# A change to a kernel

A Trainium2 kernel in raw Bass. Each change is traced through the code before it is run; then its result is given, and at the end why.

## The inputs

From the reference program:

~~~python
kernel_name = 'mk_decoder_postln_d1_seqx_r4_4ad5f7'
~~~

The reference program's inputs, by name, type and shape:

~~~text
x: float32 [16, 256, 256]
ctx_1024: float32 [16, 77, 256]
mask_BxSxS2_if1: int32 [16, 256, 77]
L0_attn_Wq: float32 [256, 1024]
L0_attn_Wk: float32 [256, 1024]
L0_attn_Wv: float32 [256, 1024]
L0_attn_Wo: float32 [1024, 256]
L0_attn_Wa: float32 [256, 16]
L0_attn_ba: float32 [16]
L0_xattn_Wq: float32 [256, 256]
L0_xattn_bq: float32 [256]
L0_xattn_Wk: float32 [256, 256]
L0_xattn_bk: float32 [256]
L0_xattn_Wv: float32 [256, 256]
L0_xattn_bv: float32 [256]
L0_xattn_Wo: float32 [256, 256]
L0_xattn_bo: float32 [256]
L0_ffn_router_w: float32 [8, 256]
L0_ffn_gate_w: float32 [8, 256, 512]
L0_ffn_gate_b: float32 [8, 512]
L0_ffn_up_w: float32 [8, 256, 512]
L0_ffn_up_b: float32 [8, 512]
L0_ffn_down_w: float32 [8, 512, 256]
L0_ffn_down_b: float32 [8, 256]
~~~

## The kernel

This version passes the check below. Parts that the changes do not touch are left out, as marked.

~~~python
from contextlib import ExitStack
import concourse.bass as bass
from concourse import mybir
F32 = mybir.dt.float32
F32R = mybir.dt.float32r
BF16 = mybir.dt.bfloat16
I32 = mybir.dt.int32
U32 = mybir.dt.uint32
ALU = mybir.AluOpType
ACT = mybir.ActivationFunctionType
AX = mybir.AxisListType
P = 128
# ... lines 13 to 17 left out
        self.B, self.N, self.D = x.shape
        self.NB = self.N // P
        self.KC = self.D // P
        self.H = 16
        self.DH = wq.shape[1] // self.H
        self.PAIRS = self.H // 2
        self.S2 = ctx.shape[1]
        self.E, _, self.FF = gate_w.shape
# ... lines 26 to 32 left out
class CrossInputs:
    def __init__(self, nc, sh, ctx, ctx_in, mask, wq, bq, wk, bk, wv, bv, wo, bo, router_w):
        D, KC, NB, S2, E = sh.D, sh.KC, sh.NB, sh.S2, sh.E
# ... lines 36 to 39 left out
        def sb(name, shape, dt=F32):
            return ctx.enter_context(nc.sbuf_tensor(name, shape, dt))
# ... lines 42 to 52 left out
        self.x1_stored, self.first_loaded = nc.alloc_semaphore("a_x1_stored"), nc.alloc_semaphore("b_first_loaded")
# ... lines 54 to 56 left out
        self.LOAD_PARTS = 3
        self.KC, self.D, self.E, self.ROWS, self.CB = KC, D, E, ROWS, CB
# ... lines 59 to 81 left out
    def keep(self, act, n, bank):
# ... lines 83 to 87 left out
        first = 2 * (n - 5) * P
        rows = P + self.block_rows(2 * (n - 5) + 1)
        return act.copy(self.ctxT[:, :, first:first + rows], bank.rearrange("p (k n) -> p k n", k=KC)[:, :, 0:rows])
    def load(self, sp, part):
        ctx_in, mask, wq, bq, wk, bk, wv, bv, wo, bo, router_w = self.sources
        KC, D, FULL, LEFT, loaded = self.KC, self.D, self.FULL, self.LEFT, self.loaded
# ... lines 94 to 114 left out
def linear_attention(nc, sh, cross, x, wq, wk, wv, wo, wa, ba, x1_dram, x1_bo_dram):
    B, N, D, H, DH, NB, KC, PAIRS = sh.B, sh.N, sh.D, sh.H, sh.DH, sh.NB, sh.KC, sh.PAIRS
    PW = H * DH
# ... lines 118 to 124 stand in the diff
        def sb(name, shape, dt=F32):
            return ctx.enter_context(nc.sbuf_tensor(name, shape, dt))
        def ps(name, shape, dt=F32):
            return ctx.enter_context(nc.psum_tensor(name, shape, dt))
        def sem(name):
            return sh.semaphore(nc, name)
# ... lines 131 to 134 left out
        wa_raw = sb("a_wa_raw", [P, KC, H])
        wa_hi, wa_lo = sb("a_wa_hi", [P, KC, H], F32R), sb("a_wa_lo", [P, KC, H], F32R)
# ... lines 137 to 170 stand in the diff
        small_loaded = sem("a_small_loaded")
        w_hi_done, w_hi_pool, w_lo_done = sem("a_w_hi_done"), sem("a_w_hi_pool"), sem("a_w_lo_done")
        wa_hi_done, wa_lo_done = sem("a_wa_hi_done"), sem("a_wa_lo_done")
        x_in_loaded, x_res_loaded, x1_stored = sem("a_x_in_loaded"), sem("a_x_res_loaded"), cross.x1_stored
        cross_turned, cross_kept, halves_step = sem("a_cross_turned"), sem("a_cross_kept"), sem("a_halves_step")
        pool_turns, vec_turns = sem("a_pool_turns"), sem("a_vec_turns")
        xT_made, x_hi_done, x_lo_done = sem("a_xT_made"), sem("a_x_hi_done"), sem("a_x_lo_done")
        z_made, z_kept, z_exp_done, dec_done = sem("a_z_made"), sem("a_z_kept"), sem("a_z_exp_done"), sem("a_dec_done")
        c_summed, c_stored = sem("a_c_summed"), sem("a_c_stored")
        c_turned, c_kept = sem("a_c_turned"), sem("a_c_kept")
        rows_loaded = [sem(f"a_rows_loaded{n}") for n in range(ROWS_AHEAD)]
# ... lines 182 to 190 stand in the diff
            sem("a_oT_done"), sem("a_oT_hi_done"), sem("a_oT_lo_done"), sem("a_y_added"))
        resid_done, ln_step, var_ready, rstd_step, x1_ready, x1_bo_ready = (
            sem("a_resid_done"), sem("a_ln_step"), sem("a_var_ready"), sem("a_rstd_step"), sem("a_x1_ready"), sem("a_x1_bo_ready"))
        block = ctx.enter_context(nc.Block())
        x_rows = x.rearrange("b (k p) d -> b p k d", p=P)
# ... lines 196 to 198 left out
            return w_raw[n % 2][:] if n < 3 else w_raw[n % 2][:].rearrange("p k (g n) -> p (k g) n", n=D)
# ... lines 200 to 206 stand in the diff
            return not isinstance(b, int) or 0 <= b + ahead < B
# ... lines 208 to 219 stand in the diff
            sp.dma_start(wa_raw[:], wa.rearrange("(k p) h -> p k h", p=P)).then_inc(small_loaded, 16)
# ... lines 221 to 225 left out
            def load_x(b):
# ... lines 227 to 234 stand in the diff
                sp.wait_ge(x1_bo_ready, b + 1)
                sp.dma_start(x1_bo_rows[b], x1_bo[:]).then_inc(x1_stored, 16)
# ... lines 237 to 239 left out
            def spread_c(b, g):
                n = b * PAIRS + g
# ... lines 242 to 267 stand in the diff
                        sp.wait_ge(x1_stored, 32)
                        sp.dma_start(cross.x_first[:], x1_rows[0]).then_inc(cross.first_loaded, 16)
# ... lines 270 to 279 stand in the diff
            pool.memset(ident[:], 0.0).then_inc(consts_step, 1)
            pool.wait_ge(consts_step, 1)
            pool.affine_select(out=ident[:], in_=ident[:], compare_op=ALU.not_equal, fill=1.0, base=0,
                               pattern=[[-1, P]], channel_multiplier=1).then_inc(ident_ready, 1)
            pool.memset(ones[:], 1.0).then_inc(consts_step, 1)
# ... lines 285 to 287 left out
            pool.memset(den_eps[:], EPS).then_inc(consts_ready, 1)
# ... lines 289 to 318 stand in the diff
            first_half = cross.first_half
            pool.memset(first_half[:], 1.0).then_inc(halves_step, 1)
            pool.wait_ge(halves_step, 1)
            pool.affine_select(out=first_half[:], in_=first_half[:], compare_op=ALU.is_ge, fill=0.0, base=0,
                               pattern=[[-32, P // 32]], channel_multiplier=1).then_inc(halves_step, 1)
            pool.wait_ge(halves_step, 2)
            pool.affine_select(out=first_half[:], in_=first_half[:], compare_op=ALU.is_ge, fill=0.0, base=15,
                               pattern=[[32, P // 32]], channel_multiplier=-1).then_inc(halves_step, 1)
        @block.scalar
        def _(act):
# ... lines 329 to 332 left out
            def x_hi(b):
                act.wait_ge(xT_made, b + 1)
# ... lines 335 to 381 stand in the diff
                act.activation(ln_var[:], mv[:, :, 1], ACT.Ln, bias=eps_col[:]).then_inc(rstd_step, 1)
# ... lines 383 to 407 stand in the diff
            act.wait_ge(small_loaded, 32)
# ... lines 409 to 412 left out
            for g in range(PAIRS):
                exp_qk(0, g, first_banks[g % 2])
                if g == 0:
                    log_decay(0)
# ... lines 417 to 426 stand in the diff
            for n in range(EARLY_TURNS):
                keep_cross(n)
            root(B - 1)
            for n in range(EARLY_TURNS, cross.turns()):
                keep_cross(n)
        @block.vector
        def _(vec):
# ... lines 434 to 440 left out
            def x_lo(b):
                vec.wait_ge(x_hi_done, b + 1)
                vec.tensor_tensor(xT_lo[:], ps_mix[:].rearrange("p (k n) -> p k n", k=KC), xT_hi[:].bitcast(F32),
                                  ALU.subtract).then_inc(x_lo_done, 1)
            def keep_z(b):
                vec.wait_ge(z_made, b + 1)
                vec.tensor_scalar(z_sb[:], zT_view, ba_shift[:, 0:1], Z_FLOOR, ALU.add, ALU.max).then_inc(z_kept, 1)
            def sum_decay(b):
                vec.wait_ge(dec_done, b + 1)
                vec.wait_ge(c_turned, b)
                vec.wait_ge(c_stored, 16 * b)
                vec.tensor_tensor_scan(cT[:], scan_ones[:], decT[:], 0.0, ALU.mult, ALU.add).then_inc(c_summed, 1)
# ... lines 453 to 483 stand in the diff
                vec.wait_ge(ln_step, NB * b + NB)
                vec.sem_inc(vec_turns, 1)
                for blk in range(NB):
                    last = vec.bn_aggr(mv[:, blk, :], stats[:, blk, :])
                last.then_inc(var_ready, 1)
            def scale_x1(b):
                vec.wait_ge(rstd_step, 2 * b + 2)
                vec.wait_ge(x1_stored, 32 * b)
                for blk in range(NB):
                    last = vec.tensor_scalar(x1[:, blk, :], resid[:, blk, :], mv[:, blk, 0:1], rstd[:, blk:blk + 1],
                                             ALU.subtract, ALU.mult)
                last.then_inc(x1_ready, 1)
                vec.wait_ge(x1_ready, b + 1)
                if isinstance(b, int) and b == 0:
                    vec.wait_ge(cross.bias_loaded, 32)
# ... lines 499 to 521 stand in the diff
            vec.wait_ge(wa_hi_done, 1)
            vec.tensor_tensor(wa_lo[:], wa_raw[:], wa_hi[:].bitcast(F32), ALU.subtract).then_inc(wa_lo_done, 1)
            vec.tensor_scalar(ba_shift[:], ba_col[:], DECAY_SHIFT, None, ALU.add).then_inc(wa_lo_done, 1)
            low_weights(1)
# ... lines 526 to 532 stand in the diff
                if g in (0, 4):
                    low_weights(2 + g // 4)
                if g == 4:
                    keep_c(0, 0)
            x_lo(1)
            all_sequences(vec, sequence)
            normalise(B - 1, PAIRS - 2)
            normalise(B - 1, PAIRS - 1)
            add_residual(B - 1)
            scale_x1(B - 1)
            vec.wait_ge(halves_step, 3)
            vec.tensor_reduce(cross.pair_mask[:, 0:1], cross.first_half[:], AX.X, ALU.add).then_inc(halves_step, 1)
            vec.wait_ge(halves_step, 4)
            vec.tensor_scalar(cross.pair_mask[:, 1:2], cross.pair_mask[:, 0:1], -1.0, 1.0, ALU.mult, ALU.add).then_inc(halves_step, 1)
            vec.wait_ge(halves_step, 5)
            for side in range(2):
                vec.tensor_scalar(cross.bk_masked[:, side, :], cross.bk_col[:], cross.pair_mask[:, side:side + 1], None, ALU.mult)
        @block.tensor
        def _(pe):
            def split_product(out, pairs):
                steps = [(lh, rh, ll, rl) for (lh, ll), (rh, rl) in pairs]
                todo = [p for lh, rh, ll, rl in steps for p in ((lh, rh), (lh, rl), (ll, rh))]
                for n, (l, r) in enumerate(todo):
                    mm = pe.matmul(out, l, r, start=(n == 0), stop=(n == len(todo) - 1))
# ... lines 557 to 563 stand in the diff
                                          x_in[:, blk, k * P:(k + 1) * P], ident[:])
                mm.then_inc(xT_made, 1)
            def project_qk(b, g, bank=ps_qk):
                pe.wait_ge(x_lo_done, b + 1)
                if bank is ps_qk and (not isinstance(b, int) or b):
                    pe.wait_ge(qk_kept, b * PAIRS + g)
                elif g >= 2:
                    pe.wait_ge(qk_kept, g - 1)
                cols = slice(g * P, (g + 1) * P)
                for n in range(2):
                    mm = split_product(bank[:, n, :], [
                        ((w_hi[n][:, k, cols], w_lo[n][:, k, cols]), (xT_hi[:, k, :], xT_lo[:, k, :]))
                        for k in range(KC)])
# ... lines 577 to 624 stand in the diff
                    pe.wait_ge(resid_done, b)
                pe.wait_ge(oT_lo_done, b * PAIRS + g + 1)
                for blk in range(NB):
                    rows = slice(blk * P, (blk + 1) * P)
                    for n, (l, r) in enumerate(((oT_hi[g % 2], wo_hi), (oT_hi[g % 2], wo_lo), (oT_lo[g % 2], wo_hi))):
                        mm = pe.matmul(ps_y[:, blk, :], l[:, rows], r[:, g, :], start=(g == 0 and blk == 0 and n == 0),
# ... lines 631 to 653 stand in the diff
            turn_x(0)
# ... lines 655 to 658 left out
            for g in range(PAIRS):
                project_qk(0, g, first_banks[g % 2])
                if g == 2:
                    turn_c(0)
                if 3 <= g <= VU + 2:
                    pe.wait_ge(w_lo_done, 3)
                    project_v(0, (g - 3) // NB, (g - 3) % NB)
# ... lines 666 to 674 stand in the diff
                cross.turn(pe, n, banks[n % len(banks)]).then_inc(cross_turned, 1)
# ... lines 676 to 681 stand in the diff
def cross_attention(nc, sh, cross, x1_dram, x1_bo_dram, mask, x2_dram, sum_dram, logits_all):
    B, N, D, H, NB, KC, S2, E = sh.B, sh.N, sh.D, sh.H, sh.NB, sh.KC, sh.S2, sh.E
    DK = D // H
# ... lines 685 to 688 left out
    PAD = 80
    HH = H // 2
    TILES = P // 32
# ... lines 692 to 699 left out
    with ExitStack() as ctx:
        def sb(name, shape, dt=F32):
            return ctx.enter_context(nc.sbuf_tensor(name, shape, dt))
        def ps(name, shape, dt=F32):
            return ctx.enter_context(nc.psum_tensor(name, shape, dt))
        def sem(name):
            return sh.semaphore(nc, name)
# ... lines 707 to 714 left out
        x_in, x_bo = sb("b_x_in", [P, NB, D]), sb("b_x_bo", [P, NB, D])
# ... lines 716 to 718 left out
        probs = [[sb(f"b_probs{n}_{blk}", [P, H, PAD]) for blk in range(NB)] for n in range(2)]
        top, den, rden = ([[sb(f"b_{x}{n}_{blk}", [P, H]) for blk in range(NB)] for n in range(2)]
                          for x in ("top", "den", "rden"))
        pT = [sb(f"b_pT{n}", [P, CHUNKS, N]) for n in range(2)]
        oT = sb("b_oT", [P, 2, N])
        resid = sb("b_resid", [P, NB, D])
# ... lines 725 to 730 left out
        ps_s = ps("b_ps_s", [P, TILES, 512])
        ps_t = ps("b_ps_t", [P, 2, 512])
        ps_m = ps("b_ps_m", [P, 2, N])
        ps_o = ps("b_ps_o", [P, 2, N])
# ... lines 735 to 747 left out
        pool_turns = sem("b_pool_turns")
        bias_ready = sem("b_bias_ready")
        xT_made, xT_kept, q_made, q_kept = sem("b_xT_made"), sem("b_xT_kept"), sem("b_q_made"), sem("b_q_kept")
        s_made, s_kept, top_done, shifted = sem("b_s_made"), sem("b_s_kept"), sem("b_top_done"), sem("b_shifted")
        exp_done, den_done, rden_done, p_normed = sem("b_exp_done"), sem("b_den_done"), sem("b_rden_done"), sem("b_p_normed")
        pT_made, pT_kept, o_made, oT_kept = sem("b_pT_made"), sem("b_pT_kept"), sem("b_o_made"), sem("b_oT_kept")
# ... lines 754 to 772 left out
        def has(b, ahead):
            return not isinstance(b, int) or 0 <= b + ahead < B
# ... lines 775 to 784 left out
            def load_x(b):
                if not isinstance(b, int) or b > 1:
                    sp.wait_ge(xT_made, b)
                sp.dma_start(x_in[:], x1_rows[b]).then_inc(x_in_loaded, 16)
# ... lines 789 to 791 left out
            def load_residual(b):
                sp.wait_ge(y_kept, b)
                sp.dma_start(x_bo[:], x1_bo_rows[b]).then_inc(x_bo_loaded, 16)
# ... lines 795 to 862 left out
            def weigh(b, par, blk):
                pool.wait_ge(rden_done, unit(b, blk) + 1)
                p = probs[par][blk][:, :, 0:S2]
                pool.tensor_tensor(p, p, over_keys(rden[par][blk]), ALU.mult).then_inc(p_normed, 1)
# ... lines 867 to 1014 left out
            def keep_v(j):
                vec.wait_ge(vv_made, j + 1)
                rows = block_rows(j)
                vec.tensor_tensor(v_rows[0:rows, j, :], ps_t[0:rows, (j + 1) % 2, 0:D], bv_rows[0:rows, :], ALU.add).then_inc(vv_kept, 1)
# ... lines 1019 to 1040 left out
            def add_residual(b):
                vec.wait_ge(x_bo_loaded, 16 * (b + 1))
                vec.wait_ge(y_made, b + 1)
                if has(b, -1):
                    vec.wait_ge(x2_ready, b)
                vec.tensor_tensor(resid[:], ps_o[:], x_bo[:], ALU.add).then_inc(y_kept, 1)
# ... lines 1047 to 1101 left out
            def project_v(j):
                rows = block_rows(j)
                if j == 1:
                    pe.wait_ge(k_four, 1)
                if j >= 2:
                    pe.wait_ge(vv_kept, j - 1)
                for k in range(KC):
                    mm = pe.matmul(ps_t[0:rows, (j + 1) % 2, 0:D], ctxT[:, k, j * P:j * P + rows], wvT[:, k, :],
                                   start=(k == 0), stop=(k == KC - 1))
                mm.then_inc(vv_made, 1)
# ... lines 1112 to 1277 left out
    E, D = sh.E, sh.D
    NBK, T, HALF, BIGS, TILES = plan.BLOCKS, plan.T, plan.HALF, plan.BIGS, plan.TILES
    with ExitStack() as ctx:
        def sb(name, shape, dt=F32):
            return ctx.enter_context(nc.sbuf_tensor(name, shape, dt))
        def sem(name):
            return sh.semaphore(nc, name)
        shifted, probs, rest = sb("r_shifted", [P, NBK, E]), sb("r_probs", [P, NBK, E]), sb("r_rest", [P, NBK, E])
# ... lines 1286 to 1295 left out
        before, ones = sb("r_before", [P, P], BF16), sb("r_ones", [P, P], BF16)
# ... lines 1297 to 1444 left out
    E, D, FF, KC = sh.E, sh.D, sh.FF, sh.KC
# ... lines 1446 to 1450 left out
    BATCHES = 2 * NBK // HOT
    with ExitStack() as ctx:
        def sb(name, shape, dt=F32):
            return ctx.enter_context(nc.sbuf_tensor(name, shape, dt))
        def ps(name, shape, dt=F32):
            return ctx.enter_context(nc.psum_tensor(name, shape, dt))
        def sem(name):
            return sh.semaphore(nc, name)
# ... lines 1459 to 1466 left out
        bias = [sb(f"e_bias{n}", [P, 2, FC]) for n in range(2)]
        dn_bias = [sb(f"e_dn_bias{n}", [P, D]) for n in range(2)]
        x_in = [sb(f"e_x_in{n}", [P, TB, D + META]) for n in range(2)]
# ... lines 1470 to 1484 left out
        ps_g, ps_u, ps_y = ([ps(f"e_ps_{x}{n}", [P, 512]) for n in range(2)] for x in "guy")
        rows_loaded, table_turned, table_ready = sem("e_rows_loaded"), sem("e_table_turned"), sem("e_table_ready")
        where_loaded, sp_turns, pool_turns = sem("e_where_loaded"), sem("e_sp_turns"), sem("e_pool_turns")
# ... lines 1488 to 1511 left out
        def has(t, ahead):
            return not isinstance(t, int) or 0 <= t + ahead < TILES
# ... lines 1514 to 1824 left out
    D, NBK = sh.D, plan.BLOCKS
# ... lines 1826 to 1830 left out
        def sb(name, shape, dt=F32):
            return ctx.enter_context(nc.sbuf_tensor(name, shape, dt))
        def sem(name):
            return sh.semaphore(nc, name)
        rows = [sb(f"f_rows{i}", [P, G, D]) for i in range(GROUPS)]
# ... lines 1836 to 1839 left out
        eps_ready, counted, var_ready, ln_done, rstd_ready, shift_ready = (
            sem("f_eps_ready"), sem("f_counted"), sem("f_var_ready"), sem("f_ln_done"), sem("f_rstd_ready"), sem("f_shift_ready"))
        act_done, vec_done, pool_done, stored = sem("f_act_done"), sem("f_vec_done"), sem("f_pool_done"), sem("f_stored")
        pool_turns, vec_turns = sem("f_pool_turns"), sem("f_vec_turns")
# ... lines 1844 to 1869 left out
            def normalise(i):
                vec.wait_ge(rstd_ready, i + 1)
                vec.scalar_tensor_tensor(shift[:, cols(i)], mv[:, cols(i), 0], -1.0, rstd[:, cols(i)], ALU.mult, ALU.mult)\
                    .then_inc(shift_ready, 1)
                n = i * G + ON_VEC
                vec.tensor_scalar(rows[i][:, ON_VEC, :], rows[i][:, ON_VEC, :], mv[:, n, 0:1], rstd[:, n:n + 1],
                                  ALU.subtract, ALU.mult).then_inc(vec_done, 1)
# ... lines 1877 to 1890 left out
            def normalise(i):
                act.wait_ge(shift_ready, i + 1)
                for j in ON_ACT:
                    n = i * G + j
                    ins = act.activation(rows[i][:, j, :], rows[i][:, j, :], ACT.Identity, bias=shift[:, n:n + 1], scale=rstd[:, n:n + 1])
                ins.then_inc(act_done, 1)
# ... lines 1897 to 1919 left out
        def sb(name, shape, dt=F32):
            return ctx.enter_context(nc.sbuf_tensor(name, shape, dt))
# ... lines 1922 to 1926 left out
        cross = CrossInputs(nc, sh, ctx, ctx_1024, mask, xWq, xbq, xWk, xbk, xWv, xbv, xWo, xbo, router_w)
# ... lines 1928 to 1952 left out
~~~

## The check

Each version is built for the chip and then run in the instruction-level simulator with its race detector on. The run must end, and the outputs must be finite and agree with the reference within bounds. A version can fail by a data race, a semaphore race, a deadlock, NaN or inf, wrong values, a read of memory that it has not written, or a refusal by the build. The simulator fills memory that was never written with NaN and refuses most reads of bytes that still belong to an earlier tile. The race detector takes semaphore waits and drains, with what follows from them, as order. Queue order serves between TensorE's matmuls and transposes, except in the row-tile case below; on another engine it does not order a compute instruction's write after an earlier compute instruction's read, whatever the distance. It also counts as data races, when nothing orders them, two engines on one PSUM bank and 32-partition quadrant, reads included; two matmuls from different row tiles of one tiling mode into one bank and quadrant; and two Pool instructions in which different Q7 cores both read or both write the same 16 partitions, the cores being counted from each operand's start partition. A wait on an engine's compute instruction covers its earlier compute instructions. Most reads of SBUF or PSUM bytes last written under another tensor's name are refused, padding included.

## Change 1, to the kernel above

~~~diff
--- before.py
+++ after.py
@@ -118,7 +118,7 @@
     HALF = PW // 2
     HEADS_HALF = HALF // DH
     VU = 2 * NB
-    TRI = N + P
+    BATCHES = PAIRS // 2
     ROWS_AHEAD = 4
     DECAY_SHIFT, EPS, Z_FLOOR = 2.0, 1e-6, -80.0
     with ExitStack() as ctx:
@@ -137,34 +137,33 @@
         ba_col, ba_shift = sb("a_ba_col", [H, 1]), sb("a_ba_shift", [H, 1])
         ident = cross.ident
         ones, scan_ones = sb("a_ones", [P, DH]), sb("a_scan_ones", [H, N])
-        x_in, x_res = sb("a_x_in", [P, NB, D]), sb("a_x_res", [P, NB, D])
+        x_in, resid = sb("a_x_in", [P, NB, D]), sb("a_resid", [P, NB, D])
         xT_hi, xT_lo = sb("a_xT_hi", [P, KC, N], F32R), sb("a_xT_lo", [P, KC, N], F32R)
-        z_sb, z_exp, decT = sb("a_z", [H, N]), sb("a_z_exp", [H, N]), sb("a_decT", [H, N])
+        z_sb, decT = sb("a_z", [H, N]), sb("a_decT", [H, N])
         cT = sb("a_cT", [H, N])
         c_col = [sb(f"a_c_col{n}", [P, NB, H]) for n in range(2)]
         c_rows = [sb(f"a_c_rows{n}", [P, 2, N]) for n in range(ROWS_AHEAD)]
         c_dram = nc.dram_tensor("a_c_scratch", [B, H, N], F32).ap()
-        qk_exp, qk_relu = ([sb(f"a_qk_{x}{n}", [P, 2, N]) for n in range(2)] for x in ("exp", "relu"))
+        x1, x1_bo = sb("a_x1", [P, NB, D]), sb("a_x1_bo", [P, NB, D])
+        qk_exp, qk_relu = [sb("a_qk_exp", [P, 2, N]), x1], [sb("a_qk_relu", [P, 2, N]), x1_bo]
         qk = [sb(f"a_qk{g}", [P, 2, N]) for g in range(PAIRS)]
         values = [sb(f"a_values{n}", [P, NB, H, DH]) for n in range(2)]
-        decay = [sb(f"a_decay{h}", [P, TRI]) for h in range(2)]
-        probs, key_sum = sb("a_probs", [P, 2, TRI]), sb("a_key_sum", [P, 2, P])
-        ln_den, rden = sb("a_ln_den", [P, N]), [sb(f"a_rden{n}", [P, N]) for n in range(2)]
+        decay_old, decay_new = sb("a_decay_old", [P, 4, N]), sb("a_decay_new", [P, 4, P])
+        probs_old, probs_new = sb("a_probs_old", [P, 4, N]), sb("a_probs_new", [P, 4, P])
+        key_sum = sb("a_key_sum", [P, 4, P])
+        rden = [sb(f"a_rden{n}", [P, N]) for n in range(2)]
         oT = [sb(f"a_oT{n}", [P, N]) for n in range(2)]
         oT_hi, oT_lo = ([sb(f"a_oT_{x}{n}", [P, NB * P], F32R) for n in range(2)] for x in ("hi", "lo"))
-        resid = sb("a_resid", [P, NB, D])
         stats, mv = sb("a_stats", [P, NB, 6]), sb("a_mv", [P, NB, 2])
         ln_var, rstd = sb("a_ln_var", [P, NB]), sb("a_rstd", [P, NB])
         eps_col, den_eps = sb("a_eps_col", [P, 1]), sb("a_den_eps", [P, 1])
-        x1, x1_bo = sb("a_x1", [P, NB, D]), sb("a_x1_bo", [P, NB, D])
         ps_mix = ps("a_ps_mix", [P, 512])
         ps_qk = ps("a_ps_qk", [P, 2, N])
-        ps_zc = ps("a_ps_zc", [P, 512])
-        ps_s = [ps(f"a_ps_s{h}", [P, 512]) for h in range(2)]
+        ps_old, ps_new = [ps(f"a_ps_old{n}", [P, 2, N]) for n in range(2)], ps("a_ps_new", [P, 4, P])
         ps_o = [ps(f"a_ps_o{n}", [P, 2, N]) for n in range(2)]
         ps_y = ps("a_ps_y", [P, NB, D])
-        c_view = ps_zc[:, N:N + NB * H].rearrange("p (b h) -> p b h", b=NB)
-        zT_view = ps_zc[0:H, 0:N]
+        c_view = ps_mix[:, 0:NB * H].rearrange("p (b h) -> p b h", b=NB)
+        zT_view = ps_mix[0:H, 0:N]
         ident_ready, consts_ready = sem("a_ident_ready"), sem("a_consts_ready")
         consts_step = sem("a_consts_step")
         raw_loaded = [sem(f"a_raw_loaded{n}") for n in range(4)]
@@ -182,9 +181,7 @@
         qk_made, qk_kept, qk_done = sem("a_qk_made"), sem("a_qk_kept"), sem("a_qk_done")
         v_made, v_done = sem("a_v_made"), sem("a_v_done")
         s_made = sem("a_s_made")
-        decay_exp = [sem(f"a_decay_exp{h}") for h in range(2)]
-        decay_masked = [sem(f"a_decay_masked{h}") for h in range(2)]
-        probs_done = [sem(f"a_probs_done{h}") for h in range(2)]
+        decay_exp, decay_masked, probs_done = sem("a_decay_exp"), sem("a_decay_masked"), sem("a_probs_done")
         keys_summed, o_made, ln_done, rden_done = (
             sem("a_keys_summed"), sem("a_o_made"), sem("a_ln_done"), sem("a_rden_done"))
         oT_done, oT_hi_done, oT_lo_done, y_added = (
@@ -200,7 +197,8 @@
         w_parts = [(w_hi[n], w_lo[n]) for n in range(3)] + [(wo_hi, wo_lo)]
         flat_qk = ps_qk[:].rearrange("p a n -> p (a n)")
         flat_o = [t[:].rearrange("p a n -> p (a n)") for t in ps_o]
-        banks = [ps_mix[:], flat_qk, ps_zc[:], ps_s[0][:], ps_s[1][:], flat_o[0], flat_o[1]]
+        flat_old = [t[:].rearrange("p a n -> p (a n)") for t in ps_old]
+        banks = [ps_mix[:], flat_qk, flat_old[0], flat_old[1], ps_new[:].rearrange("p a n -> p (a n)"), flat_o[0], flat_o[1]]
         EARLY_TURNS = 4
         first_banks = (ps_qk, ps_y)
         def has(b, ahead):
@@ -208,12 +206,12 @@
         def all_sequences(eng, sequence):
             for b in range(B):
                 sequence(b, b % 2)
-        def back(b, par, g, steps):
-            return (b, par, g - steps) if g >= steps else (b - 1, 1 - par, g - steps + PAIRS)
-        def projected_before(b, g):
-            return (b + 1, g - 1) if g else (b, PAIRS - 1)
-        def exists(b, g, steps):
-            return g >= steps or has(b, -1)
+        def pairs_back(b, k, steps):
+            batch = b * BATCHES + k - steps
+            return [(batch // BATCHES, 2 * (batch % BATCHES) + p) for p in range(2)] if batch >= 0 else []
+        def next_batch(b, k):
+            batch = b * BATCHES + k + 1
+            return [(batch // BATCHES, batch % BATCHES)] if batch < B * BATCHES else []
         @block.sync
         def _(sp):
             sp.dma_start(x_in[:], x_rows[0]).then_inc(x_in_loaded, 16)
@@ -227,8 +225,8 @@
                 sp.wait_ge(xT_made, b)
                 sp.dma_start(x_in[:], x_rows[b]).then_inc(x_in_loaded, 16)
             def load_residual(b):
-                sp.wait_ge(resid_done, b)
-                sp.dma_start(x_res[:], x_rows[b]).then_inc(x_res_loaded, 16)
+                sp.wait_ge(x1_ready, b)
+                sp.dma_start(resid[:], x_rows[b]).then_inc(x_res_loaded, 16)
             def store_x1(b):
                 sp.wait_ge(x1_ready, b + 1)
                 sp.dma_start(x1_rows[b], x1[:]).then_inc(x1_stored, 16)
@@ -242,26 +240,23 @@
                 if g == 0:
                     sp.wait_ge(c_stored, 16 * (b + 1))
                 if n >= ROWS_AHEAD:
-                    sp.wait_ge(decay_exp[1], n - ROWS_AHEAD + 1)
+                    sp.wait_ge(decay_exp, n - ROWS_AHEAD + 1)
                 two_rows = c_dram[b, 2 * g:2 * g + 2, :].rearrange("(a h) n -> a (h n)", a=1)
                 sp.dma_start(c_rows[n % ROWS_AHEAD][:].rearrange("p h n -> p (h n)"), two_rows.to_broadcast([P, 2 * N]))\
                     .then_inc(rows_loaded[n % ROWS_AHEAD], 16)
             def sequence(b):
                 for g in range(PAIRS):
-                    ahead = b * PAIRS + g + ROWS_AHEAD - 1
-                    if g and ahead < B * PAIRS:
-                        spread_c(ahead // PAIRS, ahead % PAIRS)
-                    if g == 0:
-                        if b + 2 < B:
-                            load_x(b + 2)
-                        if ahead < B * PAIRS:
-                            spread_c(ahead // PAIRS, ahead % PAIRS)
-                    if g == 1 and b < cross.LOAD_PARTS:
-                        cross.load(sp, b)
-                    if g == 3 and b >= 1:
-                        load_residual(b)
+                    ahead = b * PAIRS + g + ROWS_AHEAD
                     if g == 4 and b + 1 < B:
                         store_c(b + 1)
+                    if ahead < B * PAIRS:
+                        spread_c(ahead // PAIRS, ahead % PAIRS)
+                    if g == 0 and b + 2 < B:
+                        load_x(b + 2)
+                    if g == 1 and b >= 2:
+                        load_residual(b - 1)
+                    if g == 2 and b < cross.LOAD_PARTS:
+                        cross.load(sp, b)
                     if g == 6 and b >= 1:
                         store_x1(b - 1)
                     if (b, g) == (cross.LOAD_PARTS, 7):
@@ -270,10 +265,11 @@
             load_x(1)
             load_residual(0)
             store_c(0)
-            for g in range(ROWS_AHEAD - 1):
+            for g in range(ROWS_AHEAD):
                 spread_c(0, g)
             for b in range(B):
                 sequence(b)
+            load_residual(B - 1)
             store_x1(B - 1)
         @block.gpsimd
         def _(pool):
@@ -289,30 +285,28 @@
             for n in (2, 3):
                 pool.wait_ge(raw_loaded[n], 16)
                 pool.tensor_copy(w_parts[n][0][:], raw_view(n)).then_inc(w_hi_pool, 1)
-            def mask_decay(b, g):
-                for h in range(2):
-                    pool.wait_ge(decay_exp[h], b * PAIRS + g + 1)
-                    pool.sem_inc(pool_turns, 1)
-                    d = decay[h][:, :].rearrange("p (t i) -> p t i", i=P)[:, 0:3:2, :]
+            def mask_decay(b, k):
+                pool.wait_ge(decay_exp, 2 * (b * BATCHES + k + 1))
+                pool.sem_inc(pool_turns, 1)
+                for d in (decay_old[:, :, 0:P], decay_new[:]):
                     pool.affine_select(out=d, in_=d, compare_op=ALU.is_ge, fill=0.0, base=0,
-                                       pattern=[[0, 2], [1, P]], channel_multiplier=-1)\
-                        .then_inc(decay_masked[h], 1)
-            def sum_keys(b, g):
-                for h in range(2):
-                    pool.wait_ge(probs_done[h], b * PAIRS + g + 1)
+                                       pattern=[[0, 4], [1, P]], channel_multiplier=-1).then_inc(decay_masked, 1)
+            def sum_keys(b, k):
+                pool.wait_ge(probs_done, 3 * (b * BATCHES + k + 1))
                 pool.sem_inc(pool_turns, 1)
-                pool.tensor_tensor(key_sum[:], probs[:, :, P:N], probs[:, :, N:TRI], ALU.add).then_inc(keys_summed, 1)
+                pool.tensor_tensor(key_sum[:], probs_old[:, :, P:N], probs_new[:], ALU.add).then_inc(keys_summed, 1)
             def low_oT(b, g):
                 pool.wait_ge(oT_hi_done, b * PAIRS + g + 1)
                 pool.sem_inc(pool_turns, 1)
                 pool.tensor_tensor(oT_lo[g % 2][:], oT[g % 2][:], oT_hi[g % 2][:].bitcast(F32), ALU.subtract).then_inc(oT_lo_done, 1)
             def sequence(b, par):
-                for g in range(PAIRS):
-                    mask_decay(b, g)
-                    sum_keys(b, g)
-                    if exists(b, g, 2):
-                        before, _, pair = back(b, par, g, 2)
-                        low_oT(before, pair)
+                for k in range(BATCHES):
+                    sum_keys(b, k)
+                    for following in next_batch(b, k):
+                        mask_decay(*following)
+                    for pair in pairs_back(b, k, 1):
+                        low_oT(*pair)
+            mask_decay(0, 0)
             all_sequences(pool, sequence)
             low_oT(B - 1, PAIRS - 2)
             low_oT(B - 1, PAIRS - 1)
@@ -335,47 +329,52 @@
                 act.copy(xT_hi[:], ps_mix[:].rearrange("p (k n) -> p k n", k=KC)).then_inc(x_hi_done, 1)
             def exp_qk(b, g, bank=ps_qk):
                 n = b * PAIRS + g
+                buffer = 0 if b else g % 2
                 act.wait_ge(qk_made, n + 1)
-                if n >= 2:
+                if b:
+                    act.wait_ge(qk_done, n)
+                elif g >= 2:
                     act.wait_ge(qk_done, n - 1)
-                act.activation(qk_exp[g % 2][:], bank[:], ACT.Exp)
-                act.activation(qk_relu[g % 2][:], bank[:], ACT.Relu).then_inc(qk_kept, 1)
+                act.activation(qk_exp[buffer][:], bank[:], ACT.Exp)
+                act.activation(qk_relu[buffer][:], bank[:], ACT.Relu).then_inc(qk_kept, 1)
             def log_decay(b):
                 act.wait_ge(z_kept, b + 1)
-                act.activation(z_exp[:], z_sb[:], ACT.Exp, scale=-1.0).then_inc(z_exp_done, 1)
+                act.activation(z_sb[:], z_sb[:], ACT.Exp, scale=-1.0).then_inc(z_exp_done, 1)
                 act.wait_ge(z_exp_done, b + 1)
                 act.wait_ge(c_summed, b)
-                act.activation(decT[:], z_exp[:], ACT.Ln, bias=1.0).then_inc(dec_done, 1)
+                act.activation(decT[:], z_sb[:], ACT.Ln, bias=1.0).then_inc(dec_done, 1)
             def keep_v(b, par, half, blk):
                 act.wait_ge(v_made, b * VU + half * NB + blk + 1)
                 if not isinstance(b, int) or b >= 2:
                     act.wait_ge(o_made, (b - 1) * PAIRS)
                 act.copy(values[par][:, blk, half * HEADS_HALF:(half + 1) * HEADS_HALF, :],
                          ps_mix[:].rearrange("p (h d) -> p h d", d=DH)).then_inc(v_done, 1)
-            def exp_decay(b, par, g):
-                n = b * PAIRS + g
-                rows, c_now = c_rows[n % ROWS_AHEAD], c_col[par]
+            def exp_decay(b, g):
+                n, p = b * PAIRS + g, g % 2
+                rows, c_now = c_rows[n % ROWS_AHEAD], c_col[b % 2]
                 act.wait_ge(c_kept, b + 1)
                 act.wait_ge(rows_loaded[n % ROWS_AHEAD], 16 * (n // ROWS_AHEAD + 1))
+                act.wait_ge(probs_done, 3 * (n // 2))
                 for h in range(2):
-                    act.wait_ge(probs_done[h], n)
-                    head = 2 * g + h
-                    act.activation(decay[h][:, 0:N], rows[:, h, :], ACT.Exp,
+                    slot, head = 2 * p + h, 2 * g + h
+                    act.activation(decay_old[:, slot, :], rows[:, h, :], ACT.Exp,
                                    bias=c_now[:, 0, head:head + 1], scale=-1.0)
-                    act.activation(decay[h][:, N:TRI], rows[:, h, P:N], ACT.Exp,
-                                   bias=c_now[:, 1, head:head + 1], scale=-1.0).then_inc(decay_exp[h], 1)
+                    last = act.activation(decay_new[:, slot, :], rows[:, h, P:N], ACT.Exp,
+                                          bias=c_now[:, 1, head:head + 1], scale=-1.0)
+                last.then_inc(decay_exp, 1)
             def invert_den(b, g):
                 n = b * PAIRS + g
                 act.wait_ge(o_made, n + 1)
-                act.activation(ln_den[:], ps_o[g % 2][:, 1, :], ACT.Ln, bias=den_eps[:]).then_inc(ln_done, 1)
+                if n >= 2:
+                    act.wait_ge(oT_done, n - 1)
+                act.activation(rden[g % 2][:], ps_o[g % 2][:, 1, :], ACT.Ln, bias=den_eps[:]).then_inc(ln_done, 1)
                 act.wait_ge(ln_done, n + 1)
-                if exists(b, g, 2):
-                    act.wait_ge(oT_done, n - 1)
-                act.activation(rden[g % 2][:], ln_den[:], ACT.Exp, scale=-1.0).then_inc(rden_done, 1)
+                act.activation(rden[g % 2][:], rden[g % 2][:], ACT.Exp, scale=-1.0).then_inc(rden_done, 1)
             def high_oT(b, g):
-                act.wait_ge(oT_done, b * PAIRS + g + 1)
-                if exists(b, g, 2):
-                    act.wait_ge(y_added, b * PAIRS + g - 1)
+                n = b * PAIRS + g
+                act.wait_ge(oT_done, n + 1)
+                if n >= 2:
+                    act.wait_ge(y_added, n - 1)
                 act.copy(oT_hi[g % 2][:], oT[g % 2][:]).then_inc(oT_hi_done, 1)
             def root(b):
                 act.wait_ge(var_ready, b + 1)
@@ -383,25 +382,30 @@
                 act.wait_ge(rstd_step, 2 * b + 1)
                 act.activation(rstd[:], ln_var[:], ACT.Exp, scale=-0.5).then_inc(rstd_step, 1)
             def sequence(b, par):
-                for g in range(PAIRS):
-                    exp_decay(b, par, g)
-                    if g == 2 and has(b, 1):
-                        log_decay(b + 1)
-                    if g == 3 and has(b, -1):
+                for k in range(BATCHES):
+                    done = pairs_back(b, k, 1)
+                    if done:
+                        invert_den(*done[0])
+                    if has(b, 1):
+                        exp_qk(b + 1, 2 * k)
+                    if done:
+                        invert_den(*done[1])
+                    for nb, nk in next_batch(b, k):
+                        exp_decay(nb, 2 * nk)
+                    if has(b, 1) and k in (1, 2):
+                        keep_v(b + 1, 1 - par, k - 1, 0)
+                    for nb, nk in next_batch(b, k):
+                        exp_decay(nb, 2 * nk + 1)
+                    for pair in done:
+                        high_oT(*pair)
+                    if k == 1 and has(b, -1):
                         root(b - 1)
                     if has(b, 1):
-                        if g in (1, 2):
-                            keep_v(b + 1, 1 - par, g - 1, 0)
-                    if exists(b, g, 2):
-                        before, _, pair = back(b, par, g, 2)
-                        high_oT(before, pair)
-                    if exists(b, g, 1):
-                        before, _, pair = back(b, par, g, 1)
-                        invert_den(before, pair)
-                    if has(b, 1):
-                        exp_qk(b + 1, g)
-                        if g in (1, 2):
-                            keep_v(b + 1, 1 - par, g - 1, 1)
+                        exp_qk(b + 1, 2 * k + 1)
+                        if k in (1, 2):
+                            keep_v(b + 1, 1 - par, k - 1, 1)
+                        if k == 0:
+                            log_decay(b + 1)
                 if has(b, 2):
                     x_hi(b + 2)
             high_weights(0)
@@ -417,10 +421,13 @@
                 if 3 <= g <= VU + 2:
                     keep_v(0, 0, (g - 3) // NB, (g - 3) % NB)
             x_hi(1)
+            exp_decay(0, 0)
+            exp_decay(0, 1)
             all_sequences(act, sequence)
-            high_oT(B - 1, PAIRS - 2)
-            invert_den(B - 1, PAIRS - 1)
-            high_oT(B - 1, PAIRS - 1)
+            for g in (PAIRS - 2, PAIRS - 1):
+                invert_den(B - 1, g)
+            for g in (PAIRS - 2, PAIRS - 1):
+                high_oT(B - 1, g)
             def keep_cross(n):
                 act.wait_ge(cross_turned, n + 1)
                 cross.keep(act, n, banks[n % len(banks)]).then_inc(cross_kept, 1)
@@ -453,31 +460,34 @@
             def keep_c(b, par):
                 vec.wait_ge(c_turned, b + 1)
                 if b >= 2:
-                    vec.wait_ge(decay_exp[1], (b - 1) * PAIRS)
+                    vec.wait_ge(decay_exp, (b - 1) * PAIRS)
                 vec.tensor_copy(c_col[par][:], c_view).then_inc(c_kept, 1)
             def finish_qk(b, g):
                 vec.wait_ge(qk_kept, b * PAIRS + g + 1)
-                if not isinstance(b, int) or b:
-                    vec.wait_ge(s_made, (b - 1) * PAIRS + g + 1)
-                vec.scalar_tensor_tensor(qk[g][:], qk_exp[g % 2][:], 1.0, qk_relu[g % 2][:], ALU.min, ALU.add).then_inc(qk_done, 1)
-            def weigh(b, g):
-                vec.wait_ge(s_made, b * PAIRS + g + 1)
-                vec.wait_ge(o_made, b * PAIRS + g)
-                for h in range(2):
-                    vec.wait_ge(decay_masked[h], b * PAIRS + g + 1)
-                    vec.tensor_tensor(probs[:, h, :], ps_s[h][:, 0:TRI], decay[h][:], ALU.mult)\
-                        .then_inc(probs_done[h], 1)
+                buffer = 0 if b else g % 2
+                if b:
+                    vec.wait_ge(s_made, (b - 1) * BATCHES + g // 2 + 1)
+                vec.scalar_tensor_tensor(qk[g][:], qk_exp[buffer][:], 1.0, qk_relu[buffer][:], ALU.min, ALU.add).then_inc(qk_done, 1)
+            def weigh(b, k):
+                m = b * BATCHES + k
+                vec.wait_ge(s_made, m + 1)
+                vec.wait_ge(o_made, 2 * m)
+                vec.wait_ge(decay_masked, 2 * m + 2)
+                for p in range(2):
+                    vec.tensor_tensor(probs_old[:, 2 * p:2 * p + 2, :], ps_old[p][:], decay_old[:, 2 * p:2 * p + 2, :], ALU.mult)\
+                        .then_inc(probs_done, 1)
+                vec.tensor_tensor(probs_new[:], ps_new[:], decay_new[:], ALU.mult).then_inc(probs_done, 1)
             def normalise(b, g):
                 n = b * PAIRS + g
                 vec.wait_ge(rden_done, n + 1)
-                if exists(b, g, 2):
+                if n >= 2:
                     vec.wait_ge(oT_lo_done, n - 1)
                 vec.tensor_tensor(oT[g % 2][:], ps_o[g % 2][:, 0, :], rden[g % 2][:], ALU.mult).then_inc(oT_done, 1)
             def add_residual(b):
                 vec.wait_ge(y_added, (b + 1) * PAIRS)
                 vec.wait_ge(x_res_loaded, 16 * (b + 1))
                 vec.wait_ge(x1_ready, b)
-                vec.tensor_tensor(resid[:], ps_y[:], x_res[:], ALU.add).then_inc(resid_done, 1)
+                vec.tensor_tensor(resid[:], ps_y[:], resid[:], ALU.add).then_inc(resid_done, 1)
                 vec.wait_ge(resid_done, b + 1)
                 for blk in range(NB):
                     vec.bn_stats(stats[:, blk, :], resid[:, blk, :]).then_inc(ln_step, 1)
@@ -499,23 +509,27 @@
                 vec.tensor_tensor(x1_bo[:], x1[:], cross.bo_rows[:].unsqueeze(1).to_broadcast([P, NB, D]), ALU.add)\
                     .then_inc(x1_bo_ready, 1)
             def sequence(b, par):
-                for g in range(PAIRS):
-                    if g == 1 and has(b, 1):
+                for k in range(BATCHES):
+                    weigh(b, k)
+                    done = pairs_back(b, k, 1)
+                    if done:
+                        normalise(*done[0])
+                    if has(b, 1):
+                        finish_qk(b + 1, 2 * k)
+                    if done:
+                        normalise(*done[1])
+                    if k == 0 and has(b, 1):
                         keep_z(b + 1)
-                    if g == 4 and has(b, 1):
+                    if k == 1 and has(b, -1):
+                        add_residual(b - 1)
+                    if k == 1 and has(b, 1):
                         sum_decay(b + 1)
-                    if g == 7 and has(b, 1):
+                    if k == 2 and has(b, -1):
+                        scale_x1(b - 1)
+                    if k == 3 and has(b, 1):
                         keep_c(b + 1, 1 - par)
-                    if exists(b, g, 2):
-                        before, _, pair = back(b, par, g, 2)
-                        normalise(before, pair)
-                    if g == 0 or has(b, 1):
-                        finish_qk(*projected_before(b, g))
-                    weigh(b, g)
-                    if g == 2 and has(b, -1):
-                        add_residual(b - 1)
-                    if g == 4 and has(b, -1):
-                        scale_x1(b - 1)
+                    if has(b, 1):
+                        finish_qk(b + 1, 2 * k + 1)
                 if has(b, 2):
                     x_lo(b + 2)
             low_weights(0)
@@ -526,7 +540,7 @@
             x_lo(0)
             keep_z(0)
             vec.wait_ge(consts_ready, 1)
-            for g in range(PAIRS - 1):
+            for g in range(PAIRS):
                 finish_qk(0, g)
                 if g == 0:
                     sum_decay(0)
@@ -557,7 +571,10 @@
                 return mm
             def turn_x(b):
                 pe.wait_ge(x_in_loaded, 16 * (b + 1))
-                pe.wait_ge(v_done, VU * b)
+                if b == 1:
+                    pe.wait_ge(v_done, VU)
+                if b >= 2:
+                    pe.wait_ge(c_kept, b)
                 for k in range(KC):
                     for blk in range(NB):
                         mm = pe.transpose(ps_mix[:, k * N + blk * P:k * N + (blk + 1) * P],
@@ -577,48 +594,57 @@
                 mm.then_inc(qk_made, 1)
             def project_z(b):
                 pe.wait_ge(x_lo_done, b + 1)
-                pe.wait_ge(c_kept, b)
                 split_product(zT_view, [((wa_hi[:, k, :], wa_lo[:, k, :]), (xT_hi[:, k, :], xT_lo[:, k, :]))
                                         for k in range(KC)]).then_inc(z_made, 1)
             def turn_c(b):
                 pe.wait_ge(c_summed, b + 1)
+                if b:
+                    pe.wait_ge(v_done, VU * (b + 1))
                 for blk in range(NB):
                     mm = pe.transpose(c_view[:, blk, :], cT[:, blk * P:(blk + 1) * P], ident[0:H, 0:H])
                 mm.then_inc(c_turned, 1)
             def project_v(b, half, blk):
                 if (half, blk) == (0, 0):
-                    pe.wait_ge(x_lo_done, b + 1)
+                    pe.wait_ge(z_kept, b + 1)
+                    if b == 0:
+                        pe.wait_ge(c_kept, 1)
                 pe.wait_ge(v_done, VU * b + half * NB + blk)
                 rows, cols = slice(blk * P, (blk + 1) * P), slice(half * HALF, (half + 1) * HALF)
                 split_product(ps_mix[:], [
                     ((xT_hi[:, k, rows], xT_lo[:, k, rows]), (w_hi[2][:, k, cols], w_lo[2][:, k, cols]))
                     for k in range(KC)]).then_inc(v_made, 1)
-            def score(b, g):
-                pe.wait_ge(qk_done, b * PAIRS + g + 1)
+            def score(b, k):
+                m = b * BATCHES + k
+                pe.wait_ge(qk_done, 2 * m + 2)
+                pe.wait_ge(probs_done, 3 * m)
+                for p in range(2):
+                    for h in range(2):
+                        rows, g = slice(h * DH, (h + 1) * DH), 2 * k + p
+                        pe.matmul(ps_old[p][:, h, :], qk[g][rows, 1, 0:P], qk[g][rows, 0, :], start=True, stop=True)
+                for p in range(2):
+                    for h in range(2):
+                        rows, g = slice(h * DH, (h + 1) * DH), 2 * k + p
+                        mm = pe.matmul(ps_new[:, 2 * p + h, :], qk[g][rows, 1, P:N], qk[g][rows, 0, P:N], start=True, stop=True)
+                mm.then_inc(s_made, 1)
+            def weighted_values(b, g):
+                n, m = b * PAIRS + g, (b * PAIRS + g) // 2
+                first = 2 * (g % 2)
+                pe.wait_ge(v_done, VU * (b + 1))
+                if n >= 2:
+                    pe.wait_ge(oT_done, n - 1)
+                pe.wait_ge(probs_done, 3 * (m + 1))
+                out = [ps_o[g % 2][h * DH:(h + 1) * DH, :, :] for h in range(2)]
                 for h in range(2):
-                    pe.wait_ge(probs_done[h], b * PAIRS + g)
-                for out, j, i in ((slice(0, N), slice(0, P), slice(0, N)), (slice(N, TRI), slice(P, N), slice(P, N))):
-                    for h in range(2):
-                        rows = slice(h * DH, (h + 1) * DH)
-                        mm = pe.matmul(ps_s[h][:, out], qk[g][rows, 1, j], qk[g][rows, 0, i], start=True, stop=True)
-                mm.then_inc(s_made, 1)
-            def weighted_values(b, par, g):
-                n = b * PAIRS + g
-                pe.wait_ge(v_done, VU * (b + 1))
-                if exists(b, g, 2):
-                    pe.wait_ge(oT_done, n - 1)
+                    pe.matmul(out[h][:, 0, :], values[b % 2][:, 0, 2 * g + h, :], probs_old[:, first + h, :],
+                              start=True, stop=False, skip_group_check=True)
                 for h in range(2):
-                    pe.wait_ge(probs_done[h], n + 1)
-                out = [ps_o[g % 2][h * DH:(h + 1) * DH, :, :] for h in range(2)]
-                for j, keys, cols in ((0, slice(0, N), slice(0, N)), (1, slice(N, TRI), slice(P, N))):
-                    for h in range(2):
-                        pe.matmul(out[h][:, 0, cols], values[par][:, j, 2 * g + h, :], probs[:, h, keys],
-                                  start=(j == 0), stop=(j == 1), skip_group_check=True)
+                    pe.matmul(out[h][:, 0, P:N], values[b % 2][:, 1, 2 * g + h, :], probs_new[:, first + h, :],
+                              start=False, stop=True, skip_group_check=True)
                 for h in range(2):
-                    pe.matmul(out[h][:, 1, 0:P], ones[:], probs[:, h, 0:P], start=True, stop=True)
-                pe.wait_ge(keys_summed, n + 1)
+                    pe.matmul(out[h][:, 1, 0:P], ones[:], probs_old[:, first + h, 0:P], start=True, stop=True)
+                pe.wait_ge(keys_summed, m + 1)
                 for h in range(2):
-                    mm = pe.matmul(out[h][:, 1, P:N], ones[:], key_sum[:, h, :], start=True, stop=True)
+                    mm = pe.matmul(out[h][:, 1, P:N], ones[:], key_sum[:, first + h, :], start=True, stop=True)
                 mm.then_inc(o_made, 1)
             def add_y(b, g):
                 if g == 0:
@@ -631,23 +657,24 @@
                                        stop=(g == PAIRS - 1 and n == 2), skip_group_check=True)
                 mm.then_inc(y_added, 1)
             def sequence(b, par):
-                for g in range(PAIRS):
-                    score(b, g)
-                    if has(b, 1) and g in (1, 2):
-                        project_v(b + 1, g - 1, 0)
-                    if exists(b, g, 1):
-                        weighted_values(*back(b, par, g, 1))
-                    if exists(b, g, 3):
-                        before, _, pair = back(b, par, g, 3)
-                        add_y(before, pair)
+                for k in range(BATCHES):
+                    score(b, k)
+                    for pair in pairs_back(b, k, 1):
+                        weighted_values(*pair)
                     if has(b, 1):
-                        project_qk(b + 1, g)
-                        if g == 0:
+                        if k == 3:
+                            turn_c(b + 1)
+                        project_qk(b + 1, 2 * k)
+                        if k == 0:
                             project_z(b + 1)
-                        if g in (1, 2):
-                            project_v(b + 1, g - 1, 1)
-                        if g == 5:
-                            turn_c(b + 1)
+                    for pair in pairs_back(b, k, 2):
+                        add_y(*pair)
+                    if has(b, 1):
+                        if k in (1, 2):
+                            project_v(b + 1, k - 1, 0)
+                        project_qk(b + 1, 2 * k + 1)
+                        if k in (1, 2):
+                            project_v(b + 1, k - 1, 1)
                 if has(b, 2):
                     turn_x(b + 2)
             pe.wait_ge(ident_ready, 1)
@@ -666,9 +693,10 @@
             turn_x(1)
             pe.wait_ge(w_lo_done, 4)
             all_sequences(pe, sequence)
-            weighted_values(B - 1, (B - 1) % 2, PAIRS - 1)
+            for g in (PAIRS - 2, PAIRS - 1):
+                weighted_values(B - 1, g)
+            add_y(B - 1, PAIRS - 4)
             add_y(B - 1, PAIRS - 3)
-            add_y(B - 1, PAIRS - 2)
             def turn_cross(n):
                 if n >= len(banks):
                     pe.wait_ge(cross_kept, n - len(banks) + 1)
@@ -676,6 +704,7 @@
             pe.wait_ge(cross.loaded, 16 * cross.N_LOADS)
             for n in range(EARLY_TURNS):
                 turn_cross(n)
+            add_y(B - 1, PAIRS - 2)
             add_y(B - 1, PAIRS - 1)
             for n in range(EARLY_TURNS, cross.turns()):
                 turn_cross(n)
~~~

### Trace

**Step 1. Hunks in order.**
- `TRI` goes and `BATCHES = PAIRS // 2` comes.
- Tensors: `x_res`, `z_exp`, `ln_den` and the second `qk_exp`/`qk_relu` go; `decay`/`probs` split into `_old` [P,4,N] and `_new` [P,4,P]; `key_sum` doubles. `qk_exp[1]` is now `x1` and `qk_relu[1]` is `x1_bo`.
- PSUM: `ps_zc` and the per-head `ps_s[h]` go; `ps_old[0..1]` [P,2,N] and `ps_new` [P,4,P] come. `c_view` and `zT_view` move to `ps_mix`.
- Semaphores: `decay_exp`, `decay_masked`, `probs_done` become single.
- Helpers: `pairs_back` and `next_batch` replace `back`, `exists`, `projected_before`; `banks` is relisted.
- SP: `load_residual` fills `resid` and waits on `x1_ready`; spreads run four pairs ahead.
- Pool, ACT, DVE, PE: sequences step over batches of two pairs; prologue and tail follow.

**Step 2. Shapes and space.** `keep_v` views `ps_mix` [P,512] as heads of `DH`, and `xT` fills the same 512 as KC*N. `score` cuts a 128-row pair into two heads, so DH=64. `x1` stands in for a [P,2,N] tile and `flat_old`, `ps_new` are used as 512-column banks, which fits N=D=256, NB=KC=2. PSUM: mix, qk, old0, old1, new, o0, o1, y make eight banks of 2 KiB, the full 16 KiB. SBUF per partition: removed 2048+1024+4096+3072+3072+1024+1024 = 15360 bytes; added 4096+2048+4096+2048+2048 = 14336. The total shrinks, so space does not refuse the build.

**Step 3. Do the scores keep the two heads apart?** Old code: `pe.matmul(ps_s[h][:, out], qk[g][rows, 1, j], qk[g][rows, 0, i], ...)`, one bank per head. New code:
`rows, g = slice(h * DH, (h + 1) * DH), 2 * k + p`
`pe.matmul(ps_old[p][:, h, :], qk[g][rows, 1, 0:P], qk[g][rows, 0, :], start=True, stop=True)`.
First trip, b=0, k=0, p=0:
- h=0: operands on partitions 0..63, row tile at 0; output on partitions 0..127, columns 0..255 of bank `ps_old[0]`.
- h=1: operands on partitions 64..127, row tile at 64; output on partitions 0..127, columns 256..511 of the same bank.

Both contract over 64 rows and write 128 columns of the array, so it is one tiling mode with two row tiles. The outputs share one bank and all four quadrants.

**Step 4. Does anything order that pair?** Between the two matmuls there is no `wait_ge`. The only waits in `score` are `qk_done` and `probs_done` at its top, and the only increment is `s_made` after the last matmul. Queue order would serve for two TensorE instructions, but the check excepts different row tiles. In the Trainium skill's page "PSUM — Partial Sum Buffer" different row tiles may not access one bank at the same time, software must order them, and two such writes into one bank and quadrant raise the collision error. Disjoint columns do not help, since the rule goes by bank and quadrant. So the suspicion stands.

**Step 5. The rest of `score`.** p=1 repeats the clash in `ps_old[1]`. The second loop writes `ps_new[:, 2 * p + h, :]`, slots 0 to 3 of one bank, from row tiles 0, 64, 0, 64, which clashes there too. A middle trip (b=1, k=2) and the last (B-1, 3) run the same code. Each product is a single `start=True, stop=True` matmul, so clearing the bank's bits loses no partial sum.

**Step 6. `weighted_values`.** Here the contraction is over 128 key rows and the outputs are partitions 0..63 and 64..127 of `ps_o`: column tiles in different quadrants with one row tile. The `start=False` product onto P:N adds to what the first one wrote in its own quadrants. The ones product starts in columns N.. only after the values group has taken its last product. No clash arises.

**Step 7. Could a deadlock be met first?** First trip, with the printed prologue:
- PE `score(0,0)` needs `qk_done` 2 and `probs_done` 0; the DVE prologue gives `qk_done` 8.
- ACT's `exp_decay(0,0)`, `(0,1)` raise `decay_exp` to 2; Pool's `mask_decay(0,0)` takes `decay_masked` to 2; `weigh(0,0)` needs `s_made` 1 and `decay_masked` 2, and raises `probs_done` to 3.
- PE `project_qk(1,0)` needs `qk_kept` 8. ACT `exp_qk(1,0)` needs `qk_made` 9 and `qk_done` 8. `finish_qk(1,0)` needs `qk_kept` 9 and `s_made` 1. `keep_z(1)` comes before `finish_qk(1,1)`, and PE issues `project_z(1)` before `project_qk(1,1)`.
- ACT `exp_decay(0,2)` needs `probs_done` 3, met.

k=1: `score(0,1)` needs `probs_done` 3; `weigh(0,1)` needs `o_made` 2, from pairs 0 and 1 just before. k=3: `exp_decay(1,0)` needs `c_kept` 2; DVE's `keep_c(1,1)` follows `weigh(0,3)`, and PE's `turn_c(1)` precedes `project_qk(1,6)`. No cycle shows. In any case `score(0,0)` stands before all of these.

**Step 8. `x1` and `x1_bo` as staging.** `exp_qk` uses `buffer` 1 only for b=0, odd g. ACT writes them, and `finish_qk(0,g)` reads them after `qk_kept`. `scale_x1(0)` writes `x1` after `rstd_step` 2, which ACT raises after `exp_qk(1,0)` waited on `qk_done` 8. The last reading (g=7) is covered, under the same tensor name.

**Step 9. `resid` in place, and `ps_mix`.** `load_residual(1)` waits `x1_ready` 1, past the last reader in `scale_x1(0)`; `add_residual(1)` waits `x_res_loaded` 32. For `ps_mix`: `project_z` follows `x_lo_done`, `project_v` follows `z_kept`, `turn_c(b>=1)` follows all of `v_done`, `turn_x(b>=2)` follows `c_kept`. Each tenant waits for the previous reader.

**Step 10. Counts and Pool operands.** `decay_masked` rises 2 a batch and is awaited at 2m+2; `probs_done` rises 3 and is awaited at 3m and 3(m+1). One engine raises each. The Pool operands lie in SBUF from partition 0, so each core keeps its own 16 partitions.

**Step 11. Weighing.** The one fault found is the pair of unordered row tiles writing one bank and quadrant in `ps_old[p]`, and again in `ps_new`. It is in the first `score` call and on every schedule. Values would come out right if the writes were ordered, so the forecast is a data race of the PSUM bank kind, first between the h=0 and h=1 matmuls into `ps_old[0]`.

Verdict before the run: it fails with a data race (chance of passing: 4 in 100).

### Result

The version deadlocked.

~~~text
DeadlockException: Deadlock detected!
simulate(): machine quiescent with 13 timeline(s) still parked — deadlock:
  Core 0: ACT waits for PE, PE waits for DVE, DVE waits for ACT.
  The program has branches, so an instruction said to be still to come may never run.
  Core 0: ACT is stuck at I-1389 (TensorCopy, kernel.py:350): a_v_made (Sem143) is 0 and must be >= 1. PE I-5867 (Matmult, kernel.py:570) would add 1, but comes 6 instructions after I-5861, where PE is stuck; 63 more instructions would add to it.
  Core 0: PE is stuck at I-5861 (EventSemaphore, just before kernel.py:570): a_c_kept (Sem135) is 0 and must be >= 1. DVE I-4206 (TensorCopy, kernel.py:464) would add 1, but comes 2 instructions after I-4202, where DVE is
~~~

## Trying a fix

The message has ACT waiting for `a_v_made` 1 and PE for `a_c_kept` 1; its DVE line is cut. In the prologue at g=3, PE's `project_v(0, 0, 0)` now waits `c_kept` 1, the change's new line. ACT's `keep_v(0, 0, 0)` therefore stalls before `exp_qk(0, 4)`. DVE calls `keep_c(0, 0)` only after `finish_qk(0, 4)`, which needs `qk_kept` 5 from that very `exp_qk`. Step 7 missed this ring. The wait guards `c_view` in shared `ps_mix`, so it must stay; `keep_c` has to come one pair earlier, at g=3, after `turn_c(0)` at g=2. Behind the deadlock stands the clash of steps 3 to 5. Two heads need 1536 columns in three full banks, so one bank is always shared, and a completion wait or an explicit drain must separate the row tiles.

~~~diff
--- before.py
+++ after.py
@@ -181,5 +181,5 @@
         qk_made, qk_kept, qk_done = sem("a_qk_made"), sem("a_qk_kept"), sem("a_qk_done")
         v_made, v_done = sem("a_v_made"), sem("a_v_done")
-        s_made = sem("a_s_made")
+        s_made, s_first = sem("a_s_made"), sem("a_s_first")
         decay_exp, decay_masked, probs_done = sem("a_decay_exp"), sem("a_decay_masked"), sem("a_probs_done")
         keys_summed, o_made, ln_done, rden_done = (
@@ -547,5 +547,5 @@
                 if g in (0, 4):
                     low_weights(2 + g // 4)
-                if g == 4:
+                if g == 3:
                     keep_c(0, 0)
             x_lo(1)
@@ -618,13 +618,15 @@
                 pe.wait_ge(qk_done, 2 * m + 2)
                 pe.wait_ge(probs_done, 3 * m)
-                for p in range(2):
-                    for h in range(2):
-                        rows, g = slice(h * DH, (h + 1) * DH), 2 * k + p
+                for h in range(2):
+                    rows = slice(h * DH, (h + 1) * DH)
+                    if h == 1:
+                        pe.wait_ge(s_first, m + 1)
+                    for p in range(2):
+                        g = 2 * k + p
                         pe.matmul(ps_old[p][:, h, :], qk[g][rows, 1, 0:P], qk[g][rows, 0, :], start=True, stop=True)
-                for p in range(2):
-                    for h in range(2):
-                        rows, g = slice(h * DH, (h + 1) * DH), 2 * k + p
+                    for p in range(2):
+                        g = 2 * k + p
                         mm = pe.matmul(ps_new[:, 2 * p + h, :], qk[g][rows, 1, P:N], qk[g][rows, 0, P:N], start=True, stop=True)
-                mm.then_inc(s_made, 1)
+                    mm.then_inc(s_made if h == 1 else s_first, 1)
             def weighted_values(b, g):
                 n, m = b * PAIRS + g, (b * PAIRS + g) // 2
~~~

At g=3, `finish_qk(0, 3)` needs only `qk_kept` 4, raised before ACT's first `keep_v`, so `keep_c(0, 0)` can run and PE goes on. In `score`, all four h=0 products finish before the first h=1 product; `s_first` rises once a batch and is awaited at m+1. One semaphore is added where the change dropped three, and no space is taken. The remaining risk is a fault in later trips that the deadlock hid, or in a left-out line. Chance of passing: 82 in 100.

The patched version passed the check.

The pass confirms the moved `keep_c` and the order by `s_first` together, not `s_first` alone; the patched version was not run on a chip. "has to come one pair earlier, at g=3" is too strong: g=2 would serve, since `turn_c(0)` and `exp_qk(0, 2)` precede the parked calls. "Two heads need 1536 columns" miscounts: the 1536 columns belong to the four heads of a batch of two pairs, 768 to each row tile, which is one and a half banks. The patch cures the ring and keeps the batches of two pairs. It gives up overlap between the two heads' products; with `ps_old[h]` per head, only `ps_new` would need that order.

## Why change 1 failed

The rule comes from the code: each engine takes its queue in order, and an increment queued behind a wait that depends on it never comes. Before the change, `if g == 4:` was safe: `c_view` lay in `ps_zc`, and `project_v` waited only for `x_lo_done` and `v_done`. A chip would hang too; the Trainium skill's page "Debugging Trainium Hangs" lists unsatisfiable waits as a cause (not run).

The trace in hindsight. Step 7 went wrong. It wrote "the DVE prologue gives `qk_done` 8" and began at `score(0,0)`, taking the prologue as finished. Walking `3 <= g <= VU + 2` on PE and ACT against `if g == 4:` on DVE would have shown the ring. Its sentence that `score(0,0)` "stands before all of these" does not help, because the prologue stands before `score(0,0)`.

Step 9 closed `ps_mix` with "`project_v` follows `z_kept`" and passed over the added `c_kept` wait. Step 11's "on every schedule" falls too, since PE never reaches `score`; ordering the writes alone would leave the deadlock.

The row-tile fault of steps 3 to 5 was not reached in the failing run, and no run tested it alone. It stands by the check's rule and the PSUM page: `ps_old[p]` and `ps_new` took both row tiles unordered. In the patched version `pe.wait_ge(s_first, m + 1)` orders them.

To carry over. When a change adds a wait, follow the queue of each engine that the awaited increment depends on, prologue included, trip by trip, and check that the increment is not queued behind something the waiter must first release.
